# A change to a kernel

A Trainium2 kernel in raw Bass. Each change is traced through the code before it is run; then its result is given, and at the end why.

## The inputs

From the reference program:

~~~python
kernel_name = 'mk_rec_standalone_d1_rec_r8_a6b401'
~~~

The reference program's inputs, by name, type and shape:

~~~text
r_input_ids: int32 [512, 64]
L0_rec_item_emb: float32 [25001, 64]
L0_rec_pos_emb: float32 [64, 64]
L0_rec_ln1_g: float32 [2, 64]
L0_rec_ln1_b: float32 [2, 64]
L0_rec_Wq: float32 [2, 64, 64]
L0_rec_bq: float32 [2, 64]
L0_rec_Wk: float32 [2, 64, 64]
L0_rec_bk: float32 [2, 64]
L0_rec_Wv: float32 [2, 64, 64]
L0_rec_bv: float32 [2, 64]
L0_rec_ln2_g: float32 [2, 64]
L0_rec_ln2_b: float32 [2, 64]
L0_rec_W1: float32 [2, 64, 64]
L0_rec_b1: float32 [2, 64]
L0_rec_W2: float32 [2, 64, 64]
L0_rec_b2: float32 [2, 64]
L0_rec_lnf_g: float32 [64]
L0_rec_lnf_b: float32 [64]
L0_rec_out_item_emb: float32 [25000, 64]
~~~

## The kernel

This version passes the check below. Parts that the changes do not touch are left out, as marked.

~~~python
from contextlib import ExitStack
import concourse.bass as bass
from concourse import mybir
F32 = mybir.dt.float32
BF16 = mybir.dt.bfloat16
I32 = mybir.dt.int32
ALU = mybir.AluOpType
ACT = mybir.ActivationFunctionType
AX = mybir.AxisListType
P = 128
D = 64
EPS = 0.001
NEG = -2.0 ** 32
KEY_OFF = -2.0 ** 100
U = 4
J = 4
# ... lines 17 to 28 stand in the diff
    NITEMS = items_t.shape[1]
    B = out.shape[0]
    NROW = item_emb.shape[0]
    QL = B // 2
    LC = U * J * 2
    with ExitStack() as ctx:
        def sb(name, shape, dt=F32):
            return ctx.enter_context(nc.sbuf_tensor(name, shape, dt))
        def sem(name):
            return ctx.enter_context(nc.semaphore(name))
        banks = [ctx.enter_context(nc.psum_tensor(f"bank{i}", [P, 512], F32)) for i in range(8)]
        lo, hi = banks[:4], banks[4:]
        front = banks[:4]
        spare = banks[7]
        def back(stage, u):
            if stage == 0:
                return banks[4 + u]
            return banks[4 + ((stage - 1) * U + u) % 3]
        ident = sb("ident", [P, P])
        center = sb("center", [P, P])
# ... lines 49 to 64 stand in the diff
        bkrep = sb("bkrep", [P, W])
        ids_i = sb("ids_i", [P, n_tiles], I32)
        ids_f = sb("ids_f", [P, n_tiles])
        ids_n = sb("ids_n", [P, n_tiles])
        idx = sb("idx", [P, n_tiles], I32)
        idx_now = sb("idx_now", [P, U * T], I32)
        mask = sb("mask", [P, n_tiles])
        idl_i = sb("idl_i", [P, QL], I32)
        mlast = sb("mlast", [P, QL])
        emb = sb("emb", [P, U, W])
        seq = sb("seq", [P, U, W])
        seqT = sb("seqT", [P, U, W])
        KT = sb("KT", [P, U, W])
        V = sb("V", [P, U, W])
        xn = sb("xn", [P, U, W])
        xT = sb("xT", [P, U, W])
        QT = sb("QT", [P, U, W])
        att = sb("att", [P, U, W])
# ... lines 83 to 88 stand in the diff
        seq2 = sb("seq2", [P, U, W])
        stat = sb("stat", [P, U, T, 6])
# ... lines 91 to 97 stand in the diff
        QB = sb("QB", [P, U, ROWS])
        AB = sb("AB", [P, U, ROWS])
        s2 = sb("s2", [P, W])
        s2v = sb("s2v", [P, 4])
        PT2 = sb("PT2", [P, W])
        o2 = sb("o2", [P, P])
# ... lines 104 to 109 stand in the diff
        s_now = sem("s_now")
        s_gath = [sem(f"s_gath{u}") for u in range(U)]
        s_room = sem("s_room")
# ... lines 113 to 115 left out
        s_pre = sem("s_pre")
        s_m2 = sem("s_m2")
        s_mean = sem("s_mean")
# ... lines 119 to 125 stand in the diff
        p_K = sem("p_K")
        s_K = sem("s_K")
        p_V = sem("p_V")
# ... lines 129 to 131 left out
        p_xT = sem("p_xT")
# ... lines 133 to 138 left out
        s_exp = sem("s_exp")
        s_rec = sem("s_rec")
        s_inv = sem("s_inv")
        s_P = sem("s_P")
        p_PT = sem("p_PT")
        s_PT = sem("s_PT")
        p_z = sem("p_z")
        s_sq = sem("s_sq")
# ... lines 147 to 151 left out
        p_H = sem("p_H")
        s_H = sem("s_H")
        p_Y = sem("p_Y")
# ... lines 155 to 161 stand in the diff
        c_pc = sem("c_pc")
        c_cen = sem("c_cen")
        c_sq = sem("c_sq")
# ... lines 165 to 191 left out
        zr = xn[:, 0, 0:QL]
        zn = xn[:, 1, 0:QL]
        zx = xn[:, 2, 0:QL]
        zh = xn[:, 3, 0:QL]
        zy = att[:, 0, 0:QL]
        zt = x2T[:, 0, 0:QL]
        qml = att[:, 1, 0:QL]
        FT = att[:, 2, :]
# ... lines 200 to 204 left out
        NB = 500
        NC = 1000
        CH = NITEMS // NC
# ... lines 208 to 210 left out
        irem = [seqT[:, 0:2, :].rearrange("p a b -> p (a b)")[:, 0:NC],
                seqT[:, 2:4, :].rearrange("p a b -> p (a b)")[:, 0:NC]]
# ... lines 213 to 237 left out
        def tiles(buf, u):
            return buf[:, u, :].rearrange("p (t f) -> p t f", f=D)
        def spread(small):
            return small.unsqueeze(2).broadcast_to([P, T, D])
        n_const = [0]
        n_prep = [0]
        @block.sync
        def _(sp):
# ... lines 246 to 252 stand in the diff
            load(center[:, :], center_c)
# ... lines 254 to 265 stand in the diff
            sp.wait_ge(e_go, 1)
            for c in range(2):
                for h in range(2):
                    sp.dma_start(it32[c][D * h:D * h + D, :],
                                 items_t[:, c * NC:c * NC + NC]).then_inc(i_load[c], 16)
            def step(c2, k, more):
                c = c2 * 2 + k
                if more:
                    sp.wait_ge(i_rem, c + 1)
                    sp.wait_ge(i_hi, c + 1)
                    for h in range(2):
                        sp.dma_start(it32[k][D * h:D * h + D, :],
                                     items_t[:, bass.ds((c + 2) * NC, NC)]).then_inc(i_load[k], 16)
                for t in range(NT):
                    sp.wait_ge(o_even, (c * NT + t) + 1)
                    sp.wait_ge(o_odd, (c * NT + t) + 1)
                    sp.dma_start(out[P * t:P * t + P, bass.ds(c * NC, NC)],
                                 ost[k * NT + t]).then_inc(o_st[k], 16)
            with sp.Fori(0, (CH - 3) // 2) as c2:
                step(c2, 0, True)
                step(c2, 1, True)
            last = (CH - 3) // 2
            step(last, 0, True)
            step(last, 1, False)
            step(last + 1, 0, False)
            for k in range(2):
                sp.wait_ge(o_st[k], 16 * NT * ((CH + 1 - k) // 2))
        @block.gpsimd
        def _(pool):
            pool.memset(wbd[:, :, :], 0.0).then_inc(s_zero, 1)
            pool.memset(QB[:, :, :], 0.0).then_inc(s_zero, 1)
            def gather(i, u):
                if u == 0:
                    if not isinstance(i, int) or i > 0:
                        for v in range(U):
                            pool.wait_ge(s_gath[v], i * (16 * T))
                    pool.tensor_copy(idx_now[:, :], idx[:, bass.ds(i * (U * T), U * T)]).then_inc(s_now, 1)
                    pool.wait_ge(s_now, i + 1)
                if not isinstance(i, int) or i > 0:
                    pool.wait_ge(s_raw, (i - 1) * U + u + 1)
                pool.sem_inc(s_room, 1)
                for t in range(T):
                    pool.indirect_dma_start(
                        out=emb[:, u, D * t:D * t + D], out_offset=None, in_=item_emb,
                        in_offset=bass.IndirectOffsetOnAxis(ap=idx_now[:, u * T + t:u * T + t + 1], axis=0),
# ... lines 311 to 321 stand in the diff
            def prep(ins):
# ... lines 323 to 338 stand in the diff
                a, b = D * h, D * h + D
                blk = wbd[a:b, WV0, a:b]
# ... lines 341 to 346 stand in the diff
            prep(dve.tensor_copy(bv3[:, 0, :], bvr[:, :]))
            prep(dve.tensor_tensor(bvr[:, :], bvr[:, :], bv3[:, 0, :], ALU.subtract))
            prep(dve.tensor_copy(bv3[:, 1, :], bvr[:, :]))
            prep(dve.tensor_tensor(bvr[:, :], bvr[:, :], bv3[:, 1, :], ALU.subtract))
            prep(dve.tensor_copy(bv3[:, 2, :], bvr[:, :]))
            rows = bv_rows[:, :].rearrange("p (t f) -> p t f", f=D)
            part = [bv3[:, k, :].unsqueeze(1).broadcast_to([P, T, D]) for k in range(3)]
            prep(dve.tensor_scalar(rows, part[0], ident[:, 0:1], None, ALU.mult))
            for k in (1, 2):
                prep(dve.scalar_tensor_tensor(out=rows, in0=part[k], scalar=ident[:, k:k + 1], in1=rows,
                                              op0=ALU.mult, op1=ALU.add))
            prep(dve.memset(ones3[:, :], 1.0))
            prep(dve.memset(bkrep[:, :], 0.0))
            prep(dve.tensor_scalar(bkrep[:, :], bkrep[:, :], v1(BK1), None, ALU.add))
            causal_b = causal[:, :].unsqueeze(1).broadcast_to([P, T, D])
            pos_b = pos2[:, :].unsqueeze(1).broadcast_to([P, T, D])
            RSQRT = 11
            PRE_CHAIN = 5 + RSQRT
            def rsqrt_chain(step, v, y, t):
                step(dve.tensor_scalar(y.bitcast(I32), v.bitcast(I32), 1, None, ALU.logical_shift_right))
                step(dve.tensor_scalar(y.bitcast(I32), y.bitcast(I32), -1.0, RSQRT_MAGIC, ALU.mult, ALU.add))
                for _ in range(3):
                    step(dve.tensor_tensor(t, v, y, ALU.mult))
                    step(dve.scalar_tensor_tensor(out=t, in0=t, scalar=-0.5, in1=y, op0=ALU.mult, op1=ALU.mult))
                    step(dve.scalar_tensor_tensor(out=y, in0=t, scalar=1.5, in1=y, op0=ALU.add, op1=ALU.mult))
            def flat(k):
                return st[:, k, :, :].rearrange("p u t -> p (u t)")
            def pre_seq(i):
                for u in range(U):
                    n = i * U + u
                    m = mask[:, bass.ds(n * T, T)]
                    if not isinstance(i, int) or i > 0:
                        dve.wait_ge(p_seqT, (i - 1) * U + u + 1)
                    dve.wait_ge(s_gath[u], (i + 1) * (16 * T))
                    dve.tensor_tensor(tiles(seq, u), tiles(emb, u), pos_b, ALU.add).then_inc(s_raw, 1)
                    dve.wait_ge(s_raw, n + 1)
                    dve.tensor_tensor(tiles(seq, u), tiles(seq, u), spread(m), ALU.mult).then_inc(s_seq, 1)
            def pre_bn(i, u):
                dve.wait_ge(s_seq, i * U + u + 1)
                for t in range(T):
                    last = dve.bn_stats(stat[:, u, t, :], seq[:, u, D * t:D * t + D])
                last.then_inc(s_stat, 1)
            def pre_rstd(i):
# ... lines 390 to 397 left out
                step(dve.tensor_tensor(st[:, SUM, :, :], me, mo, ALU.add))
                step(dve.tensor_tensor(st[:, DIF, :, :], me, mo, ALU.subtract))
                step(dve.tensor_tensor(flat(DIF), flat(DIF), flat(DIF), ALU.mult))
                dve.tensor_tensor(st[:, TMP, :, :], Me, Mo, ALU.add).then_inc(s_m2, 1)
                dve.tensor_scalar(flat(MEAN), flat(SUM), 0.5, None, ALU.mult).then_inc(s_mean, 1)
                dve.wait_ge(s_m2, i + 1)
                step(dve.scalar_tensor_tensor(out=flat(TMP), in0=flat(DIF), scalar=D / 4.0, in1=flat(TMP),
                                              op0=ALU.mult, op1=ALU.add))
                step(dve.tensor_scalar(flat(VAR), flat(TMP), 1.0 / D, EPS, ALU.mult, ALU.add))
                rsqrt_chain(step, flat(VAR), flat(RSTD), flat(TMP))
            def pre_norm(i):
                dve.wait_ge(s_mean, i + 1)
                for u in range(U):
                    n = i * U + u
                    if not isinstance(i, int) or i > 0:
                        dve.wait_ge(p_xT, (i - 1) * U + u + 1)
                    dve.tensor_tensor(tiles(xn, u), tiles(seq, u), spread(st[:, MEAN, u, :]),
                                      ALU.subtract).then_inc(s_shift, 1)
                    dve.wait_ge(s_shift, n + 1)
                    dve.tensor_tensor(tiles(xn, u), tiles(xn, u), spread(st[:, RSTD, u, :]),
                                      ALU.mult).then_inc(s_xn, 1)
# ... lines 419 to 432 stand in the diff
                    dve.wait_ge(p_S, n + 1)
                    if not isinstance(i, int) or i > 0:
                        dve.wait_ge(p_PT, (i - 1) * U + u + 1)
                    sc = front[u][:, :].rearrange("p (t k) -> p t k", k=D)
                    dve.scalar_tensor_tensor(out=tiles(att, u), in0=sc, scalar=NEG, in1=causal_b,
                                             op0=ALU.max, op1=ALU.min).then_inc(s_S, 1)
# ... lines 439 to 455 stand in the diff
            def back_norm(i):
                k = [0]
                def step(ins):
# ... lines 459 to 462 left out
                step(dve.tensor_scalar(flat(VAR2), flat(SQ), 1.0 / D, EPS, ALU.mult, ALU.add))
                rsqrt_chain(step, flat(VAR2), flat(RSTD2), flat(TMP2))
                for u in range(U):
                    z = back(0, u)[:, :].rearrange("p (t f) -> p t f", f=D)
                    dve.tensor_tensor(tiles(zn_, u), z, spread(st[:, RSTD2, u, :]), ALU.mult).then_inc(s_zn, 1)
            def back_out(i):
                for u in range(U):
                    n = i * U + u
                    if not isinstance(i, int) or i > 0:
                        dve.wait_ge(c_pS, i)
                    dve.wait_ge(p_Y, n + 1)
                    dve.scalar_tensor_tensor(out=seq2T[:, u, :], in0=back(3, u)[:, :], scalar=v1(B20),
                                             in1=x2T[:, u, :], op0=ALU.add, op1=ALU.add).then_inc(s_seq2T, 1)
                dve.wait_ge(s_seq2T, i * U + U)
                cols = seq2T[:, :, :].rearrange("p u (c q) -> p u c q", q=D)[:, :, :, D - 1]
                dve.tensor_tensor(xl[:, 0, :].rearrange("p (u c) -> p u c", u=U), cols,
                                  mlast[:, bass.ds(i * LC, LC)].rearrange("p (u c) -> p u c", u=U),
                                  ALU.mult).then_inc(c_last, 1)
            def back_tokens(i):
                for u in range(U):
                    n = i * U + u
                    if not isinstance(i, int) or i > 0:
                        dve.wait_ge(c_pO, i)
                    dve.wait_ge(p_seq2, n + 1)
                    m = mask[:, bass.ds(n * T, T)]
# ... lines 488 to 498 stand in the diff
                dve.tensor_copy(xl[:, 1, :], spare[:, 0:LC]).then_inc(c_cen, 1)
                dve.wait_ge(c_cen, i + 1)
                dve.tensor_tensor(xl[:, 2, :], xl[:, 1, :], xl[:, 1, :], ALU.mult).then_inc(c_sq, 1)
            def last_norm(i):
# ... lines 503 to 508 left out
                step(dve.tensor_scalar(xl[:, 3, :], spare[:, 0:LC], EPS, None, ALU.add))
                rsqrt_chain(step, xl[:, 3, :], xl[:, 4, :], xl[:, 6, :])
                dve.tensor_tensor(xl[:, 5, :], xl[:, 1, :], xl[:, 4, :], ALU.mult).then_inc(c_xn, 1)
            def last_scores(i):
# ... lines 513 to 516 left out
                dve.tensor_reduce(s2v[:, 0:1], s2[:, :], AX.X, ALU.max, negate=True).then_inc(c_max, 1)
            def last_probs(i):
                dve.wait_ge(c_exp, i + 1)
                dve.reciprocal(s2v[:, 2:3], s2v[:, 1:2]).then_inc(c_inv, 1)
                dve.wait_ge(c_inv, i + 1)
                dve.tensor_scalar(s2[:, :], s2[:, :], s2v[:, 2:3], None, ALU.mult).then_inc(c_P, 1)
# ... lines 523 to 525 left out
            def last_store(i):
                dve.wait_ge(c_pOT, i + 1)
                src = spare[:, 0:P].rearrange("p (u m) -> p u m", u=U)
                for h in range(2):
                    a, b = D * h, D * h + D
                    last = dve.tensor_copy(OT[a:b, bass.ds(i * LC, LC)].rearrange("p (u c) -> p u c", u=U),
                                           src[a:b, :, 2 * J * h:2 * J * h + 2 * J])
                last.then_inc(c_OT, 1)
            def body(i, p, a, b, c):
# ... lines 535 to 553 left out
                if a:
                    front_qmask(i)
                    front_scores(i)
                if c:
                    last_attended(i - 2)
                if b:
# ... lines 560 to 572 stand in the diff
            pre_rstd(0)
            pre_norm(0)
            body(0, True, True, False, False)
            body(1, True, True, True, False)
            with dve.Fori(2, STEPS - 1) as i:
                body(i, True, True, True, True)
            body(STEPS - 1, False, True, True, True)
            body(STEPS, False, False, True, True)
            body(STEPS + 1, False, False, False, True)
# ... lines 582 to 585 left out
            def rsqrt():
                own(dve.reciprocal(zr, zr))
                own(dve.tensor_tensor(zt, zv, zr, ALU.mult))
                own(dve.tensor_tensor(zt, zt, zr, ALU.mult))
                own(dve.tensor_scalar(zt, zt, -0.5, 1.5, ALU.mult, ALU.add))
                own(dve.tensor_tensor(zr, zr, zt, ALU.mult))
            dve.wait_ge(c_OT, STEPS)
            dve.drain().then_inc(e_go, 1)
            dve.wait_ge(e_pe, 2)
            own(dve.tensor_scalar(qml, hi[1][:, 0:QL], 0.0, None, ALU.not_equal))
            own(dve.scalar_tensor_tensor(out=za, in0=hi[0][:, 0:QL], scalar=v1(BV1), in1=qml,
                                         op0=ALU.add, op1=ALU.mult))
            own(dve.tensor_tensor(za, za, XL[:, :], ALU.add))
# ... lines 599 to 601 left out
            dve.tensor_scalar(zv, lo[1][:, 0:QL], EPS, None, ALU.add).then_inc(e_var, 1)
            dve.wait_ge(e_act, 2)
            rsqrt()
            own(dve.tensor_tensor(zn, zc, zr, ALU.mult))
            dve.wait_ge(e_act, 3)
            dve.wait_ge(e_pe, 6)
            own(dve.scalar_tensor_tensor(out=zy, in0=lo[3][:, 0:QL], scalar=v1(B21), in1=zx,
                                         op0=ALU.add, op1=ALU.add))
            own(dve.tensor_tensor(zy, zy, mlast[:, :], ALU.mult))
# ... lines 611 to 613 left out
            dve.tensor_scalar(zv, hi[3][:, 0:QL], EPS, None, ALU.add).then_inc(e_var, 1)
# ... lines 615 to 659 left out
        def _(act):
            def front_copy(i, out, p_sem, s_sem, func=ACT.Copy, **kw):
                for u in range(U):
                    act.wait_ge(p_sem, i * U + u + 1)
                    act.activation(out[:, u, :], front[u][:, :], func, **kw).then_inc(s_sem, 1)
            def front_values(i):
                for u in range(U):
                    if not isinstance(i, int) or i > 0:
                        act.wait_ge(p_z, (i - 1) * U + u + 1)
                    act.wait_ge(p_V, i * U + u + 1)
                    act.activation(V[:, u, :], front[u][:, :], ACT.Copy).then_inc(s_V, 1)
            def front_koffT(i):
                act.wait_ge(p_koff, i + 1)
                act.activation(koffT[:, :], front[0][0:U * T, 0:P], ACT.Copy).then_inc(s_koffT, 1)
            def front_exp(i):
                for u in range(U):
                    act.wait_ge(s_max, i * U + u + 1)
                    for t in range(T):
                        blk = att[:, u, D * t:D * t + D]
                        last = act.activation(blk, blk, ACT.Exp, bias=st[:, NMAX, u, t:t + 1],
                                              accum_out=st[:, ESUM, u, t:t + 1])
                    last.then_inc(s_exp, 1)
            def back_copy(i, k, out, p_sem, s_sem, func, groups=range(U), **kw):
                for u in groups:
                    act.wait_ge(p_sem, i * U + u + 1)
                    act.activation(out[:, u, :], back(k, u)[:, :], func, **kw).then_inc(s_sem, 1)
# ... lines 686 to 688 left out
            def last_affine(i):
# ... lines 690 to 692 left out
                act.activation(XL[:, bass.ds(i * LC, LC)], xl[:, 5, :], ACT.Identity, bias=v1(LN1B1),
                               scale=v1(LN1G1)).then_inc(c_XL, 1)
            def last_query(i):
                act.wait_ge(c_pq, i + 1)
                for h in range(2):
                    a, b = D * h, D * h + D
                    last = act.activation(QB[a:b, :, 2 * J * h:2 * J * h + 2 * J],
                                          spare[a:b, 0:LC].rearrange("p (u c) -> p u c", u=U), ACT.Identity,
                                          bias=vec8[a:b, 1:2], scale=0.125)
                last.then_inc(c_QB, 1)
# ... lines 703 to 708 left out
                act.activation(s2[:, :], s2[:, :], ACT.Exp, bias=s2v[:, 0:1],
                               accum_out=s2v[:, 1:2]).then_inc(c_exp, 1)
            def last_turned(i):
# ... lines 712 to 729 stand in the diff
                if c:
                    last_keys(i - 2)
                if a:
                    front_koffT(i)
                if b:
                    back_copy(i - 1, 1, x2T, p_x2T, s_x2T, ACT.Identity, bias=v1(LN2B0), scale=v1(LN2G0))
                if a:
                    front_copy(i, xT, p_xT, s_xT, ACT.Identity, bias=v1(LN1B0), scale=v1(LN1G0))
                if c:
                    last_exp(i - 2)
                if b:
                    back_copy(i - 1, 2, HT, p_H, s_H, ACT.Relu, bias=v1(B10))
                if a:
                    front_copy(i, QT, p_Q, s_Q, ACT.Identity, bias=vec8[:, 0:1], scale=0.125)
                if c:
                    last_turned(i - 2)
                if a:
                    front_exp(i)
                    front_copy(i, PT, p_PT, s_PT)
            body(0, True, False, False)
            body(1, True, True, False)
            with act.Fori(2, STEPS) as i:
                body(i, True, True, True)
            body(STEPS, False, True, True)
            body(STEPS + 1, False, False, True)
            act.wait_ge(e_dve, 4)
            act.activation(zs, lo[0][:, 0:QL], ACT.Square).then_inc(e_act, 1)
# ... lines 757 to 763 left out
            act.activation(zs, hi[2][:, 0:QL], ACT.Square).then_inc(e_act, 1)
# ... lines 765 to 796 left out
        def _(pe):
            def mm(o, l, r, start=True):
                return pe.matmul(o, l, r, start=start, stop=True, skip_group_check=True)
            def turn(bank, src):
                for j in range(J):
                    last = pe.transpose(bank[:, P * j:P * j + P], src[:, P * j:P * j + P], ident[:, :])
                return last
            pe.wait_ge(s_prep, n_prep[0])
            pe.wait_ge(s_const, n_const[0])
            def front_seqT(i):
                for u in range(U):
                    n = i * U + u
                    if not isinstance(i, int) or i > 0:
                        pe.wait_ge(s_PT, (i - 1) * U + u + 1)
                    pe.wait_ge(s_seq, n + 1)
                    turn(front[u], seq[:, u, :]).then_inc(p_seqT, 1)
            def front_keys(i):
                for u in range(U):
                    pe.wait_ge(s_seqT, i * U + u + 1)
                    mm(front[u][:, :], wbd[:, WK0, :], seqT[:, u, :]).then_inc(p_K, 1)
            def front_values(i):
                for u in range(U):
                    pe.wait_ge(s_K, i * U + u + 1)
                    mm(front[u][:, :], ones3[:, :], bv_rows[0:3, :])
                    for j in range(J):
                        last = mm(front[u][:, P * j:P * j + P], seqT[:, u, P * j:P * j + P], wbd[:, WV0, :], False)
                    last.then_inc(p_V, 1)
            def front_koffT(i):
                pe.wait_ge(s_V, i * U + 1)
                pe.wait_ge(s_koff, i + 1)
                pe.transpose(front[0][0:U * T, 0:P], koff[:, :], ident[:, :]).then_inc(p_koff, 1)
            def front_xT(i):
                pe.wait_ge(s_koffT, i + 1)
                for u in range(U):
                    n = i * U + u
                    pe.wait_ge(s_V, n + 1)
                    pe.wait_ge(s_xn, n + 1)
                    turn(front[u], xn[:, u, :]).then_inc(p_xT, 1)
            def front_query(i):
# ... lines 836 to 850 stand in the diff
                    for h in range(2):
                        a, b = D * h, D * h + D
                        for c in range(T):
# ... lines 854 to 861 stand in the diff
                if u < U - 1:
                    pe.wait_ge(before, i * U + u + 2)
                else:
                    pe.wait_ge(same, i * U + 1)
            def back_hidden(i):
                for u in range(U):
                    back_room(i, u, s_x2T, s_H)
                    pe.wait_ge(s_x2T, i * U + u + 1)
                    mm(back(2, u)[:, :], wbd[:, W10, :], x2T[:, u, :]).then_inc(p_H, 1)
            def back_out(i):
                for u in range(U):
                    back_room(i, u, s_H, s_seq2T)
                    pe.wait_ge(s_H, i * U + u + 1)
                    mm(back(3, u)[:, :], wbd[:, W20, :], HT[:, u, :]).then_inc(p_Y, 1)
            def last_weighted(i):
                pe.wait_ge(c_QB, i + 1)
                mm(spare[:, 0:P], wbd[:, WKT1, :], QB[:, :, :].rearrange("p u c -> p (u c)")).then_inc(c_pa, 1)
            def last_scores(i):
                pe.wait_ge(c_kT, i + 1)
                for j in range(J):
                    mm(spare[:, P * j:P * j + P], sel2[:, P * j:P * j + P], koffT2[:, :], j == 0)
                mm(spare[:, :], QB[:, :, :].rearrange("p u c -> p (u c)"), bkrep[:, :], False)
                for u in range(U):
                    last = mm(spare[ROWS * u:ROWS * u + ROWS, :], AB[:, u, :], seq2T[:, u, :], False)
                last.then_inc(c_pS, 1)
# ... lines 887 to 889 left out
            def last_attend(i):
                pe.wait_ge(c_PT, i + 1)
                for u in range(U):
                    for j in range(J):
                        last = mm(spare[ROWS * u:ROWS * u + ROWS, 0:P],
                                  PT2[:, P * j + ROWS * u:P * j + ROWS * u + ROWS],
                                  seq2[:, u, P * j:P * j + P], j == 0)
                last.then_inc(c_pO, 1)
            def last_back(i):
                pe.wait_ge(c_O, i + 1)
                pe.transpose(spare[:, 0:P], o2[:, :], ident[:, :]).then_inc(c_pOT, 1)
            def back_z(i, groups):
# ... lines 902 to 908 stand in the diff
                    for j in range(J):
                        mm(back(0, u)[:, P * j:P * j + P], xT[:, u, P * j:P * j + P], center[:, :], j == 0)
                    for s in range(2):
                        a, b = D * s, D * s + D
                        for t in range(T):
                            last = mm(back(0, u)[a:b, D * t:D * t + D], PT[a:b, u, D * t:D * t + D],
                                      V[a:b, u, D * t:D * t + D], False)
                    last.then_inc(p_z, 1)
            def back_x2T(i):
                for u in range(U):
# ... lines 919 to 921 left out
                    turn(back(1, u), zn_[:, u, :]).then_inc(p_x2T, 1)
            def back_tokens(i):
                for u in range(U):
# ... lines 925 to 938 stand in the diff
                pe.wait_ge(c_last, i + 1)
                mm(spare[:, 0:LC], center[:, :], xl[:, 0, :]).then_inc(c_pc, 1)
            def last_var(i):
                pe.wait_ge(c_sq, i + 1)
                mm(spare[:, 0:LC], mean_m[:, :], xl[:, 2, :]).then_inc(c_pv, 1)
            def last_query(i):
                pe.wait_ge(c_x, i + 1)
                mm(spare[:, 0:LC], wbd[:, WQ1, :], xl[:, 7, :]).then_inc(c_pq, 1)
            def last_keys(i, b):
# ... lines 948 to 950 left out
                    pe.wait_ge(c_AB, i + 1)
                pe.wait_ge(s_koff2, i + 1)
                pe.transpose(spare[0:U * T, 0:P], koff2[:, :], ident[:, :]).then_inc(c_pk, 1)
# ... lines 954 to 967 stand in the diff
                if c:
                    last_keys(i - 2, b)
                if a:
# ... lines 971 to 978 left out
                    back_hidden(i - 1)
                if a:
                    front_query(i)
# ... lines 982 to 988 stand in the diff
                if b:
                    back_out(i - 1)
                if c:
# ... lines 992 to 1002 stand in the diff
                body(i, True, True, True)
            body(STEPS, False, True, True)
            body(STEPS + 1, False, False, True)
            pe.wait_ge(c_OT, STEPS)
            mm(hi[0][:, 0:QL], wbd[:, WV1, :], OT[:, :]).then_inc(e_pe, 1)
            mm(hi[1][:, 0:QL], mean_m[:, :], XL[:, :]).then_inc(e_pe, 1)
            pe.wait_ge(e_dve, 3)
            mm(lo[0][:, 0:QL], center[:, :], za).then_inc(e_pe, 1)
            pe.wait_ge(e_act, 1)
            mm(lo[1][:, 0:QL], mean_m[:, :], zs).then_inc(e_pe, 1)
            pe.wait_ge(e_act, 3)
            mm(lo[2][:, 0:QL], wbd[:, W11, :], zx).then_inc(e_pe, 1)
            pe.wait_ge(e_act, 4)
            mm(lo[3][:, 0:QL], wbd[:, W21, :], zh).then_inc(e_pe, 1)
            pe.wait_ge(e_dve, 12)
            mm(hi[2][:, 0:QL], center[:, :], zy).then_inc(e_pe, 1)
            pe.wait_ge(e_act, 5)
            mm(hi[3][:, 0:QL], mean_m[:, :], zs).then_inc(e_pe, 1)
            pe.wait_ge(f_split, 1)
            def product(c, k, first):
                pe.wait_ge(i_xy, c + 1)
                for t in range(NT):
                    for half in range(2):
# ... lines 1026 to 1030 left out
                        mm(b[:, 0:NB], f_hi[:, P * t:P * t + P], xs)
                        mm(b[:, 0:NB], f_mid[:, P * t:P * t + P], xs, False)
                        last = mm(b[:, 0:NB], f_hl[:, P * t:P * t + P], ys, False)
                        last.then_inc(i_mm, 1)
            product(0, 0, True)
            with pe.Fori(0, CH // 2) as c2:
                product(c2 * 2 + 1, 1, False)
                product(c2 * 2 + 2, 0, False)
def kernel(r_input_ids, L0_rec_item_emb, L0_rec_pos_emb, L0_rec_ln1_g, L0_rec_ln1_b, L0_rec_Wq, L0_rec_bq,
# ... lines 1040 to 1044 left out
    a = lambda x: np.ascontiguousarray(x)
    ids = np.asarray(r_input_ids)
    nb = ids.shape[0]
    groups = nb // (2 * T)
    g1, b1_, bq, bk, bv = (np.asarray(x) for x in (L0_rec_ln1_g, L0_rec_ln1_b, L0_rec_bq, L0_rec_bk, L0_rec_bv))
    g2, b2_, f1, f2 = (np.asarray(x) for x in (L0_rec_ln2_g, L0_rec_ln2_b, L0_rec_b1, L0_rec_b2))
    wq, wk, wv, w1, w2 = (np.asarray(x) for x in (L0_rec_Wq, L0_rec_Wk, L0_rec_Wv, L0_rec_W1, L0_rec_W2))
    vec_list = [g1[0], b1_[0], bq[0], bk[0], g2[0], b2_[0], f1[0], f2[0],
                g1[1], b1_[1], bq[1], bv[1], g2[1], b2_[1], f1[1], f2[1],
                np.asarray(L0_rec_lnf_g), np.asarray(L0_rec_lnf_b), bk[1]]
    w_list = [wq[0], wk[0], wv[0], w1[0], w2[0], wq[1], wk[1].T, wv[1], w1[1], w2[1]]
    f = np.float32
    eye = np.eye(P, dtype=f)
    blocks = np.kron(np.eye(2, dtype=f), np.ones((D, D), f))
    q = np.arange(P) % D
    causal = np.where(np.arange(D)[None, :] <= q[:, None], f(3e38), f(NEG)).astype(f)
    sel1 = np.zeros((U, T, U, J, 2, D), f)
    sel2 = np.zeros((U, T, J, U, ROWS), f)
    diag2 = np.full((U, ROWS, J, 2, D), f(3e38), f)
    for u in range(U):
        for j in range(J):
            for h in range(2):
                sel1[u, 2 * j + h, u, j, h, :] = 1
                for jj in range(J):
                    for s in range(2):
                        m = (h * J + jj) * 2 + s
                        sel2[u, 2 * j + h, j, u, m] = 1
# ... lines 1072 to 1075 left out
    arrays = {
        "ids_tok": a(ids.reshape(-1, P).T),
        "ids_last": a(ids[:, -1].reshape(groups, J, 2, 2).transpose(2, 0, 1, 3).reshape(2, -1)),
        "item_emb": a(L0_rec_item_emb),
        "vecs": a(np.stack(vec_list, 1)),
# ... lines 1081 to 1086 stand in the diff
        "mean_c": (blocks / D).astype(f),
        "causal_c": causal,
        "diag2_c": diag2.reshape(P, W),
        "sel1_c": sel1.reshape(U * T, -1),
        "sel2_c": sel2.reshape(U * T, -1),
# ... lines 1092 to 1096 left out
    build(nc, *args, out)
    r = run_bass_kernel_spmd(nc, [arrays], core_ids=[0])
    return r.results[0]["scores_out"]
~~~

## The check

Each version is built for the chip and then run in the instruction-level simulator with its race detector on. The run must end, and the outputs must be finite and agree with the reference within bounds. A version can fail by a data race, a semaphore race, a deadlock, NaN or inf, wrong values, a read of memory that it has not written, or a refusal by the build. The simulator fills memory that was never written with NaN and refuses most reads of bytes that still belong to an earlier tile.

## Change 1, to the kernel above

~~~diff
--- before.py
+++ after.py
@@ -17,12 +17,12 @@
 W = J * P
 T = 2 * J
 RSQRT_MAGIC = float(0x5F3759DF)
-(VAR, RSTD, TMP, SUM, DIF, MEAN, NMAX, ESUM, INV, QMASK, SQ, VAR2, RSTD2, TMP2, NST) = range(15)
+(VAR, RSTD, TMP, SUM, DIF, MEAN, NMAX, ESUM, INV, XSUM, QMASK, SQ, VAR2, RSTD2, TMP2, KSUM, NST) = range(17)
 ROWS = 32
 (LN1G0, LN1B0, BQ0, BK0, LN2G0, LN2B0, B10, B20,
  LN1G1, LN1B1, BQ1, BV1, LN2G1, LN2B1, B11, B21, LNFG, LNFB, BK1, NVEC) = range(20)
 WQ0, WK0, WV0, W10, W20, WQ1, WKT1, WV1, W11, W21, NW = range(11)
-def build(nc, ids_tok, ids_last, item_emb, vecs, weights, pos, bv_row, items_t,
+def build(nc, ids_tok, ids_last, item_emb, vecs, weights, pos, bv_row, ln_rows, items_t,
           ident_c, center_c, mean_c, causal_c, diag2_c, sel1_c, sel2_c, out):
     n_tiles = ids_tok.shape[1]
     STEPS = n_tiles // (U * T)
@@ -49,16 +49,16 @@
         mean_m = sb("mean_m", [P, P])
         causal = sb("causal", [P, D])
         diag2 = sb("diag2", [P, W])
-        sel1f = sb("sel1f", [U * T, U * J * P])
         sel1 = sb("sel1", [U * T, U * J * P], BF16)
-        sel2f = sb("sel2f", [U * T, J * P])
         sel2 = sb("sel2", [U * T, J * P], BF16)
         vec = sb("vec", [P, NVEC])
         vec8 = sb("vec8", [P, 2])
         wbd = sb("wbd", [P, NW, P])
-        wmean = sb("wmean", [P, 4])
+        wmean = sb("wmean", [P, 5])
         pos2 = sb("pos2", [P, D])
         bvr = sb("bvr", [P, D])
+        gain_row = sb("gain_row", [P, D])
+        bias_row = sb("bias_row", [P, D])
         bv3 = sb("bv3", [P, 3, D], BF16)
         bv_rows = sb("bv_rows", [P, W], BF16)
         ones3 = sb("ones3", [3, P], BF16)
@@ -83,6 +83,9 @@
         PT = sb("PT", [P, U, W])
         zq = sb("zq", [P, U, W])
         zn_ = sb("zn", [P, U, W])
+        xg = sb("xg", [P, U, W])
+        sel1f = zq[0:U * T, :, :].rearrange("p u w -> p (u w)")
+        sel2f = zn_[0:U * T, 0, :]
         x2T = sb("x2T", [P, U, W])
         HT = sb("HT", [P, U, W])
         seq2T = sb("seq2T", [P, U, W])
@@ -91,7 +94,6 @@
         st = sb("st", [P, NST, U, T])
         koff = sb("koff", [P, U * T])
         koffT = sb("koffT", [U * T, P], BF16)
-        ksum2 = sb("ksum2", [P, U * T])
         koff2 = sb("koff2", [P, U * T])
         koffT2 = sb("koffT2", [U * T, P], BF16)
         xl = sb("xl", [P, 8, LC])
@@ -104,6 +106,7 @@
         XL = sb("XL", [P, QL])
         OT = sb("OT", [P, QL])
         s_const = sem("s_const")
+        s_ids = sem("s_ids")
         s_zero = sem("s_zero")
         s_prep = sem("s_prep")
         s_idx = sem("s_idx")
@@ -119,7 +122,8 @@
         s_shift = sem("s_shift")
         s_koff = sem("s_koff")
         s_xn = sem("s_xn")
-        p_qsum = sem("p_qsum")
+        s_xg = sem("s_xg")
+        s_xsum = sem("s_xsum")
         s_qm = sem("s_qm")
         p_seqT = sem("p_seqT")
         s_seqT = sem("s_seqT")
@@ -155,7 +159,6 @@
         s_seq2T = sem("s_seq2T")
         p_seq2 = sem("p_seq2")
         s_seq2 = sem("s_seq2")
-        p_ksum2 = sem("p_ksum2")
         s_ksum2 = sem("s_ksum2")
         s_koff2 = sem("s_koff2")
         c_last = sem("c_last")
@@ -246,7 +249,7 @@
             def load(dst, src):
                 sp.dma_start(dst, src).then_inc(s_const, 16)
                 n_const[0] += 16
-            load(ids_i[:, :], ids_tok)
+            sp.dma_start(ids_i[:, :], ids_tok).then_inc(s_ids, 16)
             for h in range(2):
                 load(idl_i[D * h:D * h + D, :], ids_last[h:h + 1, :].broadcast_to([D, QL]))
             load(ident[:, :], ident_c)
@@ -254,12 +257,14 @@
             load(mean_m[:, :], mean_c)
             load(causal[:, :], causal_c)
             load(diag2[:, :], diag2_c)
-            load(sel1f[:, :], sel1_c)
-            load(sel2f[:, :], sel2_c)
+            load(sel1f, sel1_c)
+            load(sel2f, sel2_c)
             for h in range(2):
                 load(vec[D * h:D * h + D, :], vecs)
                 load(pos2[D * h:D * h + D, :], pos)
             load(bvr[:, :], bv_row.broadcast_to([P, D]))
+            load(gain_row[:, :], ln_rows[0:1, :].broadcast_to([P, D]))
+            load(bias_row[:, :], ln_rows[1:2, :].broadcast_to([P, D]))
             sp.wait_ge(s_zero, 1)
             for h in range(2):
                 load(wbd[D * h:D * h + D, :, D * h:D * h + D], weights)
@@ -311,11 +316,26 @@
                     ).then_inc(s_gath[u], 16)
             pool.wait_ge(s_idx, 1)
             pool.wait_ge(s_zero, 2)
+            gain_b = gain_row[:, :].unsqueeze(1).broadcast_to([P, T, D])
+            def gained(i):
+                for u in range(U):
+                    if not isinstance(i, int) or i > 0:
+                        pool.wait_ge(s_xsum, (i - 1) * U + u + 1)
+                    pool.wait_ge(s_xn, i * U + u + 1)
+                    pool.tensor_tensor(tiles(xg, u), tiles(xn, u), gain_b, ALU.mult).then_inc(s_xg, 1)
             for u in range(U):
                 gather(0, u)
-            with pool.Fori(1, STEPS) as i:
+            gather(1, 0)
+            gather(1, 1)
+            pool.wait_ge(s_const, n_const[0])
+            gained(0)
+            gather(1, 2)
+            gather(1, 3)
+            with pool.Fori(2, STEPS) as i:
                 for u in range(U):
                     gather(i, u)
+                gained(i - 1)
+            gained(STEPS - 1)
         @block.vector
         def _(dve):
             step_no = n_prep
@@ -323,16 +343,17 @@
                 step_no[0] += 1
                 ins.then_inc(s_prep, 1)
                 dve.wait_ge(s_prep, step_no[0])
-            dve.wait_ge(s_const, n_const[0])
+            dve.wait_ge(s_ids, 16)
             prep(dve.tensor_copy(ids_f[:, :], ids_i[:, :]))
             prep(dve.tensor_scalar(mask[:, :], ids_f[:, :], float(NROW - 1), None, ALU.not_equal))
             prep(dve.tensor_scalar(ids_n[:, :], ids_f[:, :], 0.0, float(NROW), ALU.is_lt, ALU.mult))
             prep(dve.tensor_tensor(ids_f[:, :], ids_f[:, :], ids_n[:, :], ALU.add))
             prep(dve.tensor_scalar(ids_f[:, :], ids_f[:, :], 0.0, float(NROW - 1), ALU.max, ALU.min))
             dve.tensor_copy(idx[:, :], ids_f[:, :]).then_inc(s_idx, 1)
+            dve.wait_ge(s_const, n_const[0])
             prep(dve.tensor_scalar(mlast[:, :], idl_i[:, :], float(NROW - 1), None, ALU.not_equal))
-            prep(dve.tensor_copy(sel1[:, :], sel1f[:, :]))
-            prep(dve.tensor_copy(sel2[:, :], sel2f[:, :]))
+            prep(dve.tensor_copy(sel1[:, :], sel1f))
+            prep(dve.tensor_copy(sel2[:, :], sel2f))
             prep(dve.tensor_scalar(vec8[:, 0:1], v1(BQ0), 0.125, None, ALU.mult))
             prep(dve.tensor_scalar(vec8[:, 1:2], v1(BQ1), 0.125, None, ALU.mult))
             for h in range(2):
@@ -341,6 +362,7 @@
                 prep(dve.tensor_reduce(wmean[a:b, 0:1], blk, AX.X, ALU.add))
                 prep(dve.tensor_scalar(wmean[a:b, 1:2], wmean[a:b, 0:1], 1.0 / D, None, ALU.mult))
                 prep(dve.tensor_scalar(blk, blk, wmean[a:b, 1:2], None, ALU.subtract))
+            prep(dve.tensor_reduce(wmean[:, 4:5], bias_row[:, :], AX.X, ALU.add))
             prep(dve.tensor_reduce(wmean[:, 2:3], bvr[:, :], AX.X, ALU.add))
             prep(dve.tensor_scalar(wmean[:, 3:4], wmean[:, 2:3], 1.0 / D, None, ALU.mult))
             prep(dve.tensor_scalar(bvr[:, :], bvr[:, :], wmean[:, 3:4], None, ALU.subtract))
@@ -419,14 +441,16 @@
                 dve.tensor_scalar(koff[:, :], flat(SUM), 0.0, KEY_OFF, ALU.is_equal, ALU.mult).then_inc(s_koff, 1)
             def front_qmask(i):
                 for u in range(U):
-                    dve.wait_ge(p_qsum, i * U + u + 1)
-                    nat = front[u][:, 0:T].rearrange("p (j h) -> p j h", h=2)
-                    scl = st[:, QMASK, u, :].rearrange("p (j s) -> p j s", s=2)
-                    for h in range(2):
-                        for s in range(2):
-                            last = dve.tensor_scalar(scl[D * h:D * h + D, :, s], nat[D * s:D * s + D, :, h],
-                                                     0.0, None, ALU.not_equal)
-                    last.then_inc(s_qm, 1)
+                    dve.wait_ge(s_xg, i * U + u + 1)
+                    dve.tensor_reduce(st[:, XSUM, u, :], tiles(xg, u), AX.X, ALU.add).then_inc(s_xsum, 1)
+                dve.wait_ge(s_xsum, i * U + U)
+                nat = st[:, XSUM, :, :].rearrange("p u (j h) -> p (u j) h", h=2)
+                scl = st[:, QMASK, :, :].rearrange("p u (j s) -> p (u j) s", s=2)
+                for h in range(2):
+                    for s in range(2):
+                        last = dve.tensor_scalar(scl[D * h:D * h + D, :, s], nat[D * s:D * s + D, :, h],
+                                                 wmean[D * s:D * s + D, 4:5], 0.0, ALU.add, ALU.not_equal)
+                last.then_inc(s_qm, 1)
             def front_scores(i):
                 for u in range(U):
                     n = i * U + u
@@ -439,17 +463,17 @@
                     dve.wait_ge(s_S, n + 1)
                     dve.tensor_reduce(st[:, NMAX, u, :], tiles(att, u), AX.X, ALU.max,
                                       negate=True).then_inc(s_max, 1)
-            def front_norm(i):
-                for u in range(U):
-                    n = i * U + u
-                    dve.wait_ge(s_exp, n + 1)
-                    dve.reciprocal(st[:, INV, u, :], st[:, ESUM, u, :]).then_inc(s_rec, 1)
-                    dve.wait_ge(s_rec, n + 1)
-                    dve.tensor_tensor(st[:, INV, u, :], st[:, INV, u, :], st[:, QMASK, u, :],
-                                      ALU.mult).then_inc(s_inv, 1)
-                    dve.wait_ge(s_inv, n + 1)
-                    dve.tensor_tensor(tiles(att, u), tiles(att, u), spread(st[:, INV, u, :]),
-                                      ALU.mult).then_inc(s_P, 1)
+            def front_norm(i, u):
+                n = i * U + u
+                dve.wait_ge(s_exp, n + 1)
+                dve.reciprocal(st[:, INV, u, :], st[:, ESUM, u, :]).then_inc(s_rec, 1)
+                dve.wait_ge(s_rec, n + 1)
+                dve.wait_ge(s_qm, i + 1)
+                dve.tensor_tensor(st[:, INV, u, :], st[:, INV, u, :], st[:, QMASK, u, :],
+                                  ALU.mult).then_inc(s_inv, 1)
+                dve.wait_ge(s_inv, n + 1)
+                dve.tensor_tensor(tiles(att, u), tiles(att, u), spread(st[:, INV, u, :]),
+                                  ALU.mult).then_inc(s_P, 1)
             def back_square_sum(i, u):
                 dve.wait_ge(s_sq, i * U + u + 1)
                 dve.tensor_reduce(st[:, SQ, u, :], tiles(zq, u), AX.X, ALU.add).then_inc(s_ss, 1)
@@ -488,11 +512,12 @@
                     dve.tensor_tensor(tiles(seq2, u), back(4, u)[:, :].rearrange("p (t f) -> p t f", f=D),
                                       spread(m), ALU.mult).then_inc(s_seq2, 1)
             def back_key_mask(i):
-                dve.wait_ge(p_ksum2, i + 1)
-                dve.tensor_tensor(ksum2[:, :], back(5, 0)[:, 0:U * T], mask[:, bass.ds(i * (U * T), U * T)],
-                                  ALU.mult).then_inc(s_ksum2, 1)
+                for u in range(U):
+                    dve.wait_ge(s_seq2, i * U + u + 1)
+                    last = dve.tensor_reduce(st[:, KSUM, u, :], tiles(seq2, u), AX.X, ALU.add)
+                last.then_inc(s_ksum2, 1)
                 dve.wait_ge(s_ksum2, i + 1)
-                dve.tensor_scalar(koff2[:, :], ksum2[:, :], 0.0, KEY_OFF,
+                dve.tensor_scalar(koff2[:, :], flat(KSUM), 0.0, KEY_OFF,
                                   ALU.is_equal, ALU.mult).then_inc(s_koff2, 1)
             def last_centre(i):
                 dve.wait_ge(c_pc, i + 1)
@@ -560,13 +585,20 @@
                     back_out(i - 1)
                 if c:
                     last_store(i - 2)
+                if a:
+                    front_norm(i, 0)
                 if b:
                     back_tokens(i - 1)
+                if a:
+                    front_norm(i, 1)
+                if b:
                     last_centre(i - 1)
+                if a:
+                    front_norm(i, 2)
+                    front_norm(i, 3)
+                if b:
                     back_key_mask(i - 1)
                     last_norm(i - 1)
-                if a:
-                    front_norm(i)
             pre_seq(0)
             for u in range(U):
                 pre_bn(0, u)
@@ -712,18 +744,20 @@
                 act.wait_ge(c_pPT, i + 1)
                 act.activation(PT2[:, :], spare[:, :], ACT.Copy).then_inc(c_PT, 1)
             def body(i, a, b, c):
+                if a:
+                    front_copy(i, seqT, p_seqT, s_seqT)
                 if c:
                     last_affine(i - 2)
-                if a:
-                    front_copy(i, seqT, p_seqT, s_seqT)
+                if b:
+                    back_copy(i - 1, 0, zq, p_z, s_sq, ACT.Square, (0,))
                 if c:
                     last_query(i - 2)
                 if b:
-                    back_copy(i - 1, 0, zq, p_z, s_sq, ACT.Square, (0, 1))
+                    back_copy(i - 1, 0, zq, p_z, s_sq, ACT.Square, (1, 2))
                 if c:
                     last_weighted(i - 2)
                 if b:
-                    back_copy(i - 1, 0, zq, p_z, s_sq, ACT.Square, (2, 3))
+                    back_copy(i - 1, 0, zq, p_z, s_sq, ACT.Square, (3,))
                 if a:
                     front_copy(i, KT, p_K, s_K, ACT.Identity, bias=v1(BK0))
                     front_values(i)
@@ -836,15 +870,9 @@
                 for u in range(U):
                     pe.wait_ge(s_xT, i * U + u + 1)
                     mm(front[u][:, :], wbd[:, WQ0, :], xT[:, u, :]).then_inc(p_Q, 1)
-            def front_qsum(i):
+            def front_scores(i):
                 for u in range(U):
                     pe.wait_ge(s_Q, i * U + u + 1)
-                    for j in range(J):
-                        last = mm(front[u][:, 2 * j:2 * j + 2], xT[:, u, P * j:P * j + P], mean_m[:, 0:P:D], j == 0)
-                    last.then_inc(p_qsum, 1)
-            def front_scores(i):
-                for u in range(U):
-                    pe.wait_ge(s_qm, i * U + u + 1)
                     for j in range(J):
                         mm(front[u][:, P * j:P * j + P], sel1[:, (u * J + j) * P:(u * J + j) * P + P],
                            koffT[:, :], j == 0)
@@ -854,8 +882,8 @@
                             last = mm(front[u][a:b, D * c:D * c + D], QT[a:b, u, D * c:D * c + D],
                                       KT[a:b, u, D * c:D * c + D], False)
                     last.then_inc(p_S, 1)
-            def front_turn(i):
-                for u in range(U):
+            def front_turn(i, groups):
+                for u in groups:
                     pe.wait_ge(s_P, i * U + u + 1)
                     turn(front[u], att[:, u, :]).then_inc(p_PT, 1)
             def back_room(i, u, before, same):
@@ -902,7 +930,7 @@
                 for u in groups:
                     if not isinstance(i, int) or i > 0:
                         if u < U - 1:
-                            pe.wait_ge(s_ksum2, i)
+                            pe.wait_ge(s_seq2, i * U)
                         else:
                             pe.wait_ge(c_AB, i)
                     pe.wait_ge(s_PT, i * U + u + 1)
@@ -925,14 +953,6 @@
                     back_room(i, u, s_seq2T, s_seq2)
                     pe.wait_ge(s_seq2T, i * U + u + 1)
                     turn(back(4, u), seq2T[:, u, :]).then_inc(p_seq2, 1)
-            def back_sums(i):
-                pe.wait_ge(s_seq2, i * U + 2)
-                for u in range(U):
-                    for j in range(J):
-                        c = (u * J + j) * 2
-                        last = mm(back(5, 0)[:, c:c + 2], seq2T[:, u, P * j:P * j + P], mean_m[:, 0:P:D],
-                                  c == 0)
-                last.then_inc(p_ksum2, 1)
             def last_centre(i):
                 if not isinstance(i, int) or i > 0:
                     pe.wait_ge(c_OT, i)
@@ -954,14 +974,16 @@
             def body(i, a, b, c):
                 if a:
                     front_seqT(i)
+                if b:
+                    back_z(i - 1, (0,))
                 if c:
                     last_query(i - 2)
                 if b:
-                    back_z(i - 1, (0, 1))
+                    back_z(i - 1, (1, 2))
                 if c:
                     last_weighted(i - 2)
                 if b:
-                    back_z(i - 1, (2, 3))
+                    back_z(i - 1, (3,))
                 if a:
                     front_keys(i)
                     front_values(i)
@@ -982,7 +1004,6 @@
                 if c:
                     last_turn(i - 2)
                 if a:
-                    front_qsum(i)
                     front_scores(i)
                 if c:
                     last_attend(i - 2)
@@ -992,11 +1013,14 @@
                     last_back(i - 2)
                 if b:
                     back_tokens(i - 1)
+                if a:
+                    front_turn(i, (0, 1))
+                if b:
                     last_centre(i - 1)
-                    back_sums(i - 1)
+                if a:
+                    front_turn(i, (2, 3))
+                if b:
                     last_var(i - 1)
-                if a:
-                    front_turn(i)
             body(0, True, False, False)
             body(1, True, True, False)
             with pe.Fori(2, STEPS) as i:
@@ -1081,6 +1105,7 @@
         "weights": a(np.stack(w_list, 1)),
         "pos": a(L0_rec_pos_emb),
         "bv_row": a(bv[0:1]),
+        "ln_rows": a(np.stack([g1[0], b1_[0]])),
         "items_t": a(np.asarray(L0_rec_out_item_emb).T),
         "ident_c": eye,
         "center_c": (eye - blocks / D).astype(f),
~~~

### Trace

1. Hunks in order.
- Constants: the `st` planes grow to 17 (XSUM, KSUM), and `ln_rows` becomes an argument.
- Allocations: `sel1f` and `sel2f` lose their tensors; `wmean` gets 5 columns; `gain_row` and `bias_row` [P,64] are added.
- `xg` [P,4,512] is added. `sel1f` becomes a view of `zq`, and `sel2f` a view of `zn_`. `ksum2` goes.
- Semaphores: `s_ids`, `s_xg`, `s_xsum` are added; `p_qsum`, `p_ksum2` go.
- Sync: ids go on `s_ids`; two row loads are added.
- Pool: `gained` (xn times gain into xg) is interleaved with `gather`.
- Vector prep: an earlier wait on `s_ids`, and `wmean[:,4:5]` as the bias sum.
- `front_qmask` reduces xg and increments `s_qm` once per step. `front_norm` is per group, and `back_key_mask` reduces seq2. The Vector body is reordered.
- ACT body: squares are split 0 / 1,2 / 3.
- PE: `front_qsum` and `back_sums` go; scores wait on `s_Q`; `front_turn` takes groups; `back_z` is split and waits on `s_seq2`. The host adds `ln_rows`.

2. Aliases. `sel1f` is zq[0:32], 4*512 = 2048 columns, and sel1 has U*J*P = 2048. `sel2f` has 512 columns, J*P = 512. The readers are prep copies counted in `s_prep`. zq's next writer is ACT behind `p_z`, and PE passes `pe.wait_ge(s_prep, n_prep[0])` before any matmul. zn_ is written by Vector in `back_norm`, behind data PE produced. Both aliases hold. xg's 8 KiB per partition is paid for by the 10 KiB released, so space is no concern.

3. Constants. `n_const` is filled while the sync block is written, which precedes pool and vector in the text, so `pool.wait_ge(s_const, n_const[0])` carries the full total, and it stands before `gained(0)`. `wait_ge(s_ids, 16)` covers the one ids DMA; the preps up to `idx` read only ids. `bias_row` is read after the s_const wait.

4. Query mask. xT is gain*xn + bias, so its feature sum is XSUM plus the bias sum. For s and h the input starts at partition 64s, the scalar at 64s and the output at 64h; input and scalar share a quadrant. `s_xsum >= i*U+U` precedes the masks, and `s_qm >= i+1` precedes the INV product. One increment per step matches. A fully masked token gives xn = 0 and so the bias sum alone, as before.

5. Removed waits. PE no longer waits on `s_qm`; scores write front[u] after `s_Q`, which marks ACT's read of that bank as done. `back(5,0)` was bank 5 and is gone. For u = 0..2, `back_z` uses banks 4..6, whose last readers are the seq2 multiplies out of back(4,u) (banks 4,5,6,4); `s_seq2 >= i*U` covers them. Group 3 uses bank 7 under `c_AB`, unchanged.

6. Turns. `front_turn` (0,1) waits on `s_P` for groups 0 and 1. Vector gives `front_norm(i,0)`, `back_tokens`, `front_norm(i,1)`, `last_centre`. PE gives `back_tokens`, turn 0,1, `last_centre`. Vector's `last_centre` needs `c_pc`, which PE issues after turns 0,1; those need s_P of groups 0,1, already issued on Vector. No cycle there. For the ACT and PE splits, square 0 follows z 0 on both sides; the Vector calls of that region are left out.

7. Pool order, first trips. Sequence: gather(0,0..3), gather(1,0), gather(1,1), gained(0), gather(1,2), gather(1,3); then for i = 2: gather(2,0..3), gained(1); for i = 3: gather(3,..), gained(2); at the end gained(STEPS-1). `gained(1)` waits s_xsum >= u+1 and s_xn >= 4+u+1. gather(2,u) waits s_raw >= 4+u+1, given by pre_seq(1) in Vector body 0. Is a deadlock possible? Vector's front_qmask(1) in body 1 waits s_xg >= 5, which pool reaches after gather(2), whose needs (pre_seq(1), s_gath of step 1) are met earlier. None appears.

8. xg reuse. Pool's write of step i waits `s_xsum, (i - 1) * U + u + 1`, the Vector reduce of step i-1. That direction is closed.

9. xn reuse. Pool now reads xn in `pool.tensor_tensor(tiles(xg, u), tiles(xn, u), gain_b, ALU.mult)`. What holds Vector's next write of xn until that read has ended? The writer is `pre_norm`, whose waits are `s_mean` and `p_xT, (i - 1) * U + u + 1`. `p_xT` says that PE has transposed xn; PE's `front_xT` waits on s_koffT, s_V and s_xn, none of which comes from pool's multiply.

10. Could Vector have waited on s_xg earlier in its own order? s_xg is waited for only in `front_qmask`. The printed end of the Vector body, from `front_qmask(i)` to `last_norm`, calls no pre_norm, yet bodies with p true must compute the next step's xn, since only `pre_norm(0)` stands outside. So pre_norm(i+1) is in left-out lines 535 to 553, ahead of `front_qmask(i)`. Those lines are unchanged and s_xg and s_xsum are new names, so no wait on either can stand there.

11. A middle trip with numbers. Body(1) on Vector: pre_norm(2), group 0, writes xn[:,0] once s_mean >= 3 and p_xT >= 5. Pool's `gained(1)`, group 0, reads xn[:,0] once s_xn >= 5 and s_xsum >= 1, increments s_xg to 5, and Vector waits for 5 only later, in front_qmask(1). Does another pool signal order them? pre_seq(2) waits s_gath at 3*16T, but those DMAs are issued before gained(1) in pool's order. s_now and s_room increments of step 2 also precede it. Nothing connects the read's end to the write.

12. Step 0 differs slightly: gather(1,2) and gather(1,3) follow gained(0) in pool's queue, and pre_seq(1) waits for them. But the skill's GPSIMD page says consecutive Pool instructions are no barrier between the cores, so even that is issue order only. From step 1 on not even this exists.

13. Consequence: Vector's subtract into xn for step 2 and Pool's read of xn for step 1 touch the same SBUF bytes unordered. A late pool would also make the mask sum come from wrong tokens, though the nonzero test might hide it.

14. Key mask. `back_key_mask` waits s_seq2 per group, reduces, and waits `s_ksum2` before reading KSUM; seq2 already carries the mask multiply. Sound.

15. Weighing: bounds, PSUM banks and space close, and no deadlock shows in the printed lines. The one open fault is the missing order between `gained(i)`'s read of xn and `pre_norm(i+1)`'s write, present on every schedule as an unordered pair from step 1 on. Wrong values would be only a possible effect of it. The forecast is a data race on xn.

Verdict before the run: it fails with a data race (chance of passing: 10 in 100).

### Result

The version failed with a data race.

~~~text
RaceCondition: Single-core race (core 0)
WRITE(xn) without proper synchronization with prior op READ(xn) which is Pool instruction #58, but this WRITE is only synchronized with Pool instructions through #40.
Prior Instruction I-394 :  PL TensorTensor wait:S[s_xn]>=1 out=[dt.float32@xg_set:[[2048, 128], [1, 512]]] in=[dt.float32@xn_set:[[2048, 128], [1, 512]], dt.float32@gain_row_set:[[64, 128], [0, 8], [1, 64]]] op=AluOpType.mult  update:S[s_xg]++1
Current Instruction I-891 : DVE TensorTensor wait:S[p_xT]>=1 out=[dt.float32@xn_set:[[2048, 128], [1, 512]]] in=[dt.float32@seq_set:[[2048, 128], [1, 512]], dt.float32@st_set+160:[[512, 128], [1, 8], [0, 64]]] op=AluOpType.subtract  update:S[s_shift]++1
~~~

## Trying a fix

Step 9 found it. I-891 is group 0's subtract in `pre_norm(1)` (`s_xn` and `p_xT` waits at 1), I-394 the read in `gained(0)`, so step 12's first trip races too. `pre_norm` must await the previous step's `s_xg` for the same group before writing `xn`.

~~~diff
--- before.py
+++ after.py
@@ -434,4 +434,5 @@
                     if not isinstance(i, int) or i > 0:
                         dve.wait_ge(p_xT, (i - 1) * U + u + 1)
+                        dve.wait_ge(s_xg, (i - 1) * U + u + 1)
                     dve.tensor_tensor(tiles(xn, u), tiles(seq, u), spread(st[:, MEAN, u, :]),
                                       ALU.subtract).then_inc(s_shift, 1)
~~~

`gained` adds one to `s_xg` per group, so `(i - 1) * U + u + 1` marks the end of the matching read. The new risk is a deadlock: `gained(i - 1)` needs `s_xn` of step i-1, `s_xsum` of step i-2 and gathers freed by `pre_seq(i - 1)`, all earlier in Vector's order than `pre_norm(i)`. No cycle shows. No space or increment changes; a second race in left-out lines, hidden so far, is the remaining doubt. Chance of passing: 87 in 100.

The patched version passed the check.

The pass confirms that waiting for Pool's multiply closes the reported race and that this wait causes no deadlock in the simulator; the patched version was not run on a chip. The patch cures the fault and adds one wait per group. It gives up the overlap of that multiply with Vector's next write of the same group. That `pre_norm(i)` follows the signals the forecast lists rests partly on left-out lines. No other printed place needs the wait.

## Why change 1 failed

A write to `xn` must be ordered after every earlier read of it, on whichever engine the read runs. The rule comes from the message and the code. In the kernel before the change PE was the only other engine printed as reading `xn` in the loop, so `p_xT` was enough.

A chip would be exposed too: the Trainium skill's architecture page says that engines run in parallel and that unsynchronised access to the same memory is a real hazard.

The trace in hindsight. The forecast was right. Step 9 decided it, by asking what holds the write of `xn` behind Pool's read.

Step 15 is too narrow in "present on every schedule as an unordered pair from step 1 on": the reported pair is already `gained(0)` against `pre_norm(1)`, so it starts at step 0. Step 12 had come near to this by calling the step 0 link "issue order only". Step 1 is false in "the `st` planes grow to 17": `range(17)` makes `NST` 16, so the planes grow from 14 to 16, and the message shows it in the `st_set` partition step of 512 = 16*4*8. The verdict does not rest on it.

Step 10 rested on left-out lines for the place of `pre_norm(i+1)`; the reported subtract confirms that the call for step 1 exists. The pass of the patched version settles the doubts about deadlock, aliases and banks in steps 2 to 7 for the simulator. The wrong mask sum of step 13 would follow from this same race, and the added wait removes that risk.

To carry over. When a change adds a reader on another engine to a buffer reused each step, look at the next writer's waits and check that they put the write after the new reader's completion, directly or through a chain of waits, as well as after the old reader's.
